# Reordering the start of the attention block: layer-weight loads, table scaling and prologue waits

A Trainium2 kernel in raw Bass, reviewed for correctness before it was run.

## The reference

~~~python
import numpy as np
import jax
import jax.numpy as jnp
def _softmax(x, axis=-1):
    return jax.nn.softmax(x, axis=axis)
def _gelu(x):
    return jax.nn.gelu(x, approximate=True)
def _silu(x):
    return jax.nn.silu(x)
def _sigmoid(x):
    return jax.nn.sigmoid(x)
def _layernorm(x, axis=-1, eps=1e-05):
    m = jnp.mean(x, axis=axis, keepdims=True)
    v = jnp.var(x, axis=axis, keepdims=True)
    return (x - m) / jnp.sqrt(v + eps)
def _scatter_add(tgt, idx, src, axis=0):
    return tgt.at[idx].add(src)
def _segment_sum(src, seg, n):
    return jax.ops.segment_sum(src, seg, n)
kernel_name = 'mk_recurrent_d1_jaxref_r4_60df3b'
def setup_inputs(seed: int=0):
    np.random.seed(seed)
    _w = jnp.asarray
    def _L0_attn_setup():
        import jax, jax.numpy as jnp
        import numpy as np
        def _rope_cos_sin(m, d, dtype=jnp.float32):
            i = jnp.arange(d // 2, dtype=dtype)
            theta = jnp.power(jnp.asarray(10000.0, dtype), -2.0 * (i - 1.0) / d)
            pos = jnp.arange(m, dtype=dtype)
            ang = pos[:, None] * theta[None, :]
            return (jnp.cos(ang), jnp.sin(ang))
        def _rotate(t, cos, sin):
            te = t[..., 0::2]
            to = t[..., 1::2]
            re = te * cos + to * sin
            ro = -te * sin + to * cos
            return jnp.stack((re, ro), axis=-1).reshape(t.shape)
        key = jax.random.key(seed)
        k1, k2, k3, k4 = jax.random.split(key, 4)
        b, m, d = (4, 512, 256)
        scale = 1.0 / np.sqrt(d)
        return {'x': jax.random.normal(k1, (b, m, d), dtype=jnp.float32), 'w_q': jax.random.normal(k2, (d, d), dtype=jnp.float32) * scale, 'w_k': jax.random.normal(k3, (d, d), dtype=jnp.float32) * scale, 'w_v': jax.random.normal(k4, (d, d), dtype=jnp.float32) * scale}
    _L0_attn_in = _L0_attn_setup()
    def _L0_ffn_setup():
        import jax, jax.numpy as jnp
        import numpy as np
        DIM = 256
        DEPTH = 2
        HEADS = 8
        DIM_HEAD = 64
        WINDOW = 128
        INNER = HEADS * DIM_HEAD
        HID = int(DIM * 4 * 2 / 3)
        B, N = (2, 2048)
        QK_SCALE = 8.0
        def shift_token(t):
            t1, t2 = jnp.split(t, 2, axis=-1)
            t2 = jnp.pad(t2, ((0, 0), (1, 0), (0, 0)))[:, :-1]
            return jnp.concatenate([t1, t2], axis=-1)
        def l2norm(t):
            return t / jnp.clip(jnp.linalg.norm(t, axis=-1, keepdims=True), 1e-12)
        def rotate_half(x):
            x1, x2 = jnp.split(x, 2, axis=-1)
            return jnp.concatenate([-x2, x1], axis=-1)
        def rotary_xpos(q, k):
            n = q.shape[-2]
            half_idx = jnp.arange(0, DIM_HEAD, 2, dtype=jnp.float32)
            inv_freq = 1.0 / 10000.0 ** (half_idx / DIM_HEAD)
            t = jnp.arange(n, dtype=jnp.float32)
            freqs = t[:, None] * inv_freq[None, :]
            freqs = jnp.concatenate([freqs, freqs], axis=-1)
            base = (half_idx + 0.4 * DIM_HEAD) / (1.4 * DIM_HEAD)
            power = (t - n // 2) / float(WINDOW // 2)
            scale = base[None, :] ** power[:, None]
            scale = jnp.concatenate([scale, scale], axis=-1)
            cos, sin = (jnp.cos(freqs), jnp.sin(freqs))
            q = q * cos * scale + rotate_half(q) * sin * scale
            k = k * cos / scale + rotate_half(k) * sin / scale
            return (q, k)
        def local_attention(q, k, v):
            b, h, n, d = q.shape
            w = n // WINDOW
            bq = q.reshape(b, h, w, WINDOW, d) * QK_SCALE
            bk = k.reshape(b, h, w, WINDOW, d)
            bv = v.reshape(b, h, w, WINDOW, d)
            def look_around(t):
                p = jnp.pad(t, ((0, 0), (0, 0), (1, 0), (0, 0), (0, 0)))
                return jnp.concatenate([p[:, :, :w], p[:, :, 1:]], axis=3)
            bk, bv = (look_around(bk), look_around(bv))
            bt = jnp.arange(n).reshape(w, WINDOW)
            btp = jnp.pad(bt, ((1, 0), (0, 0)), constant_values=-1)
            btk = jnp.concatenate([btp[:w], btp[1:]], axis=1)
            sim = jnp.einsum('bhwid,bhwjd->bhwij', bq, bk)
            i = bt[:, :, None]
            j = btk[:, None, :]
            mask = (i < j) | (i > j + WINDOW) | (j == -1)
            sim = jnp.where(mask, -jnp.finfo(sim.dtype).max, sim)
            attn = jax.nn.softmax(sim, axis=-1)
            out = jnp.einsum('bhwij,bhwjd->bhwid', attn, bv)
            return out.reshape(b, h, n, d)
        def _layer(x, wqkv, qs, ksc, wo, lg, lb, w1, b1, w2, b2):
            b, n, _ = x.shape
            h = shift_token(x)
            qkv = h @ wqkv
            q, k, v = jnp.split(qkv, 3, axis=-1)
            to_heads = lambda t: t.reshape(b, n, HEADS, DIM_HEAD).transpose(0, 2, 1, 3)
            q, k, v = (to_heads(q), to_heads(k), to_heads(v))
            q = l2norm(q) * qs
            k = l2norm(k) * ksc
            q, k = rotary_xpos(q, k)
            o = local_attention(q, k, v)
            o = o.transpose(0, 2, 1, 3).reshape(b, n, INNER)
            x = x + o @ wo
            h = shift_token(x)
            mu = h.mean(-1, keepdims=True)
            var = h.var(-1, keepdims=True)
            h = (h - mu) / jnp.sqrt(var + 1e-05) * lg + lb
            h = h @ w1 + b1
            a, g = jnp.split(h, 2, axis=-1)
            h = a * jax.nn.gelu(g, approximate=False)
            x = x + h @ w2 + b2
            return x
        key = jax.random.key(seed)
        ks = jax.random.split(key, 6)
        return {'x': jax.random.normal(ks[0], (B, N, DIM), jnp.float32), 'wqkv': jax.random.normal(ks[1], (DEPTH, DIM, 3 * INNER), jnp.float32) * 0.02, 'q_scale': jnp.ones((DEPTH, DIM_HEAD), jnp.float32), 'k_scale': jnp.ones((DEPTH, DIM_HEAD), jnp.float32), 'wo': jax.random.normal(ks[2], (DEPTH, INNER, DIM), jnp.float32) * 0.02, 'ln_g': jnp.ones((DEPTH, DIM), jnp.float32), 'ln_b': jnp.zeros((DEPTH, DIM), jnp.float32), 'w1': jax.random.normal(ks[3], (DEPTH, DIM, 2 * HID), jnp.float32) * 0.02, 'b1': jnp.zeros((DEPTH, 2 * HID), jnp.float32), 'w2': jax.random.normal(ks[4], (DEPTH, HID, DIM), jnp.float32) * 0.02, 'b2': jnp.zeros((DEPTH, DIM), jnp.float32)}
    _L0_ffn_in = _L0_ffn_setup()
    _d = {'L0_attn_x': _L0_attn_in['x'], 'L0_attn_w_q': _L0_attn_in['w_q'], 'L0_attn_w_k': _L0_attn_in['w_k'], 'L0_attn_w_v': _L0_attn_in['w_v'], 'L0_ffn_wqkv': _L0_ffn_in['wqkv'], 'L0_ffn_q_scale': _L0_ffn_in['q_scale'], 'L0_ffn_k_scale': _L0_ffn_in['k_scale'], 'L0_ffn_wo': _L0_ffn_in['wo'], 'L0_ffn_ln_g': _L0_ffn_in['ln_g'], 'L0_ffn_ln_b': _L0_ffn_in['ln_b'], 'L0_ffn_w1': _L0_ffn_in['w1'], 'L0_ffn_b1': _L0_ffn_in['b1'], 'L0_ffn_w2': _L0_ffn_in['w2'], 'L0_ffn_b2': _L0_ffn_in['b2']}
    _x0 = _d['L0_attn_x']
    _d['L0_attn_x'] = jax.random.normal(jax.random.fold_in(jax.random.key(seed), 1), (8, 512, 256), dtype=_x0.dtype)
    del _x0
    return _d
def reference(L0_attn_x, L0_attn_w_q, L0_attn_w_k, L0_attn_w_v, L0_ffn_wqkv, L0_ffn_q_scale, L0_ffn_k_scale, L0_ffn_wo, L0_ffn_ln_g, L0_ffn_ln_b, L0_ffn_w1, L0_ffn_b1, L0_ffn_w2, L0_ffn_b2):
    def _L0_attn_ref(x, w_q, w_k, w_v):
        import jax, jax.numpy as jnp
        import numpy as np
        def _rope_cos_sin(m, d, dtype=jnp.float32):
            i = jnp.arange(d // 2, dtype=dtype)
            theta = jnp.power(jnp.asarray(10000.0, dtype), -2.0 * (i - 1.0) / d)
            pos = jnp.arange(m, dtype=dtype)
            ang = pos[:, None] * theta[None, :]
            return (jnp.cos(ang), jnp.sin(ang))
        def _rotate(t, cos, sin):
            te = t[..., 0::2]
            to = t[..., 1::2]
            re = te * cos + to * sin
            ro = -te * sin + to * cos
            return jnp.stack((re, ro), axis=-1).reshape(t.shape)
        b, m, d = x.shape
        q = jnp.einsum('bmd,ed->bme', x, w_q)
        k = jnp.einsum('bmd,ed->bme', x, w_k)
        v = jnp.einsum('bmd,ed->bme', x, w_v)
        cos, sin = _rope_cos_sin(m, d, x.dtype)
        q_rot = _rotate(q, cos, sin)
        k_rot = _rotate(k, cos, sin)
        scores = jnp.einsum('bqd,bkd->bqk', q_rot, k_rot) / jnp.sqrt(jnp.asarray(d, x.dtype))
        causal = jnp.tril(jnp.ones((m, m), dtype=bool))
        scores = jnp.where(causal[None], scores, jnp.asarray(-jnp.inf, scores.dtype))
        attn = jax.nn.softmax(scores, axis=-1)
        return jnp.einsum('bqk,bkd->bqd', attn, v)
    def _L0_ffn_ref(x, wqkv, q_scale, k_scale, wo, ln_g, ln_b, w1, b1, w2, b2):
        import jax, jax.numpy as jnp
        import numpy as np
        DIM = 256
        DEPTH = 2
        HEADS = 8
        DIM_HEAD = 64
        WINDOW = 128
        INNER = HEADS * DIM_HEAD
        HID = int(DIM * 4 * 2 / 3)
        B, N = (2, 2048)
        QK_SCALE = 8.0
        def shift_token(t):
            t1, t2 = jnp.split(t, 2, axis=-1)
            t2 = jnp.pad(t2, ((0, 0), (1, 0), (0, 0)))[:, :-1]
            return jnp.concatenate([t1, t2], axis=-1)
        def l2norm(t):
            return t / jnp.clip(jnp.linalg.norm(t, axis=-1, keepdims=True), 1e-12)
        def rotate_half(x):
            x1, x2 = jnp.split(x, 2, axis=-1)
            return jnp.concatenate([-x2, x1], axis=-1)
        def rotary_xpos(q, k):
            n = q.shape[-2]
            half_idx = jnp.arange(0, DIM_HEAD, 2, dtype=jnp.float32)
            inv_freq = 1.0 / 10000.0 ** (half_idx / DIM_HEAD)
            t = jnp.arange(n, dtype=jnp.float32)
            freqs = t[:, None] * inv_freq[None, :]
            freqs = jnp.concatenate([freqs, freqs], axis=-1)
            base = (half_idx + 0.4 * DIM_HEAD) / (1.4 * DIM_HEAD)
            power = (t - n // 2) / float(WINDOW // 2)
            scale = base[None, :] ** power[:, None]
            scale = jnp.concatenate([scale, scale], axis=-1)
            cos, sin = (jnp.cos(freqs), jnp.sin(freqs))
            q = q * cos * scale + rotate_half(q) * sin * scale
            k = k * cos / scale + rotate_half(k) * sin / scale
            return (q, k)
        def local_attention(q, k, v):
            b, h, n, d = q.shape
            w = n // WINDOW
            bq = q.reshape(b, h, w, WINDOW, d) * QK_SCALE
            bk = k.reshape(b, h, w, WINDOW, d)
            bv = v.reshape(b, h, w, WINDOW, d)
            def look_around(t):
                p = jnp.pad(t, ((0, 0), (0, 0), (1, 0), (0, 0), (0, 0)))
                return jnp.concatenate([p[:, :, :w], p[:, :, 1:]], axis=3)
            bk, bv = (look_around(bk), look_around(bv))
            bt = jnp.arange(n).reshape(w, WINDOW)
            btp = jnp.pad(bt, ((1, 0), (0, 0)), constant_values=-1)
            btk = jnp.concatenate([btp[:w], btp[1:]], axis=1)
            sim = jnp.einsum('bhwid,bhwjd->bhwij', bq, bk)
            i = bt[:, :, None]
            j = btk[:, None, :]
            mask = (i < j) | (i > j + WINDOW) | (j == -1)
            sim = jnp.where(mask, -jnp.finfo(sim.dtype).max, sim)
            attn = jax.nn.softmax(sim, axis=-1)
            out = jnp.einsum('bhwij,bhwjd->bhwid', attn, bv)
            return out.reshape(b, h, n, d)
        def _layer(x, wqkv, qs, ksc, wo, lg, lb, w1, b1, w2, b2):
            b, n, _ = x.shape
            h = shift_token(x)
            qkv = h @ wqkv
            q, k, v = jnp.split(qkv, 3, axis=-1)
            to_heads = lambda t: t.reshape(b, n, HEADS, DIM_HEAD).transpose(0, 2, 1, 3)
            q, k, v = (to_heads(q), to_heads(k), to_heads(v))
            q = l2norm(q) * qs
            k = l2norm(k) * ksc
            q, k = rotary_xpos(q, k)
            o = local_attention(q, k, v)
            o = o.transpose(0, 2, 1, 3).reshape(b, n, INNER)
            x = x + o @ wo
            h = shift_token(x)
            mu = h.mean(-1, keepdims=True)
            var = h.var(-1, keepdims=True)
            h = (h - mu) / jnp.sqrt(var + 1e-05) * lg + lb
            h = h @ w1 + b1
            a, g = jnp.split(h, 2, axis=-1)
            h = a * jax.nn.gelu(g, approximate=False)
            x = x + h @ w2 + b2
            return x
        for l in range(DEPTH):
            x = _layer(x, wqkv[l], q_scale[l], k_scale[l], wo[l], ln_g[l], ln_b[l], w1[l], b1[l], w2[l], b2[l])
        return x
    x = L0_attn_x
    xn = _layernorm(x, axis=-1)
    s = _L0_attn_ref(xn, L0_attn_w_q, L0_attn_w_k, L0_attn_w_v)
    g = _silu(_L0_ffn_ref(xn, L0_ffn_wqkv, L0_ffn_q_scale, L0_ffn_k_scale, L0_ffn_wo, L0_ffn_ln_g, L0_ffn_ln_b, L0_ffn_w1, L0_ffn_b1, L0_ffn_w2, L0_ffn_b2))
    x = x + s * g
    return x
_drawn_inputs = setup_inputs
def setup_inputs(seed=0):
    import zlib
    import numpy as np
    out = dict(_drawn_inputs(seed))
    spreads = {'L0_ffn_q_scale': (1.0, 0.6),
     'L0_ffn_k_scale': (1.0, 0.6),
     'L0_ffn_ln_g': (1.0, 0.6),
     'L0_ffn_ln_b': (0.0, 0.8),
     'L0_ffn_b1': (0.0, 0.8),
     'L0_ffn_b2': (0.0, 2.0)}
    factors = {'L0_ffn_wqkv': 7.236, 'L0_ffn_wo': 7.031, 'L0_ffn_w1': 8.0, 'L0_ffn_w2': 8.0}
    for name, (base, spread) in spreads.items():
        noise = np.random.default_rng([zlib.crc32(name.encode()), seed]).standard_normal(out[name].shape)
        drawn = base * np.exp(spread * noise) if base else spread * noise
        out[name] = jnp.asarray(drawn.astype(out[name].dtype))
    for name, factor in factors.items():
        out[name] = (out[name] * factor).astype(out[name].dtype)
    return out
~~~

## The kernel before

This version passed the check below.

Parts that the change does not touch are left out, as marked.

~~~python
from contextlib import ExitStack
import numpy as np
import concourse.bass as bass
from concourse import mybir
ALU = mybir.AluOpType
ACT = mybir.ActivationFunctionType
AX = mybir.AxisListType
F32 = mybir.dt.float32
F32R = mybir.dt.float32r
BF16 = mybir.dt.bfloat16
P = 128
B, N, D = 8, 512, 256
TT = N // P
KD = D // P
HEADS, DH = 8, 64
INNER = HEADS * DH
HID = int(D * 4 * 2 / 3)
HFULL = HID // P
HREM = HID - HFULL * P
HT = HFULL + 1
W1T = 2 * HFULL + 1
GATE0 = 64
LAYERS = 2
PAIRS = HEADS // 2
UNITS = 2 * PAIRS
QK_SCALE = 8.0
EPS = 1e-5
XW = 2 * (N + 4)
X1 = N + 4
NLE = "natural_log_exp_and_others"
SILU = "silu_and_others"
# ... lines 32 to 44 left out
class Weights:
    def __init__(self, ctx, nc, io):
        def sb(name, shape, dt=F32):
            return ctx.enter_context(nc.sbuf_tensor("w_" + name, shape, dt))
# ... lines 49 to 70 left out
        self.S = {n: ctx.enter_context(nc.semaphore("w_" + n)) for n in names}
    def load_wqkv(self, sp, layer, stage):
        for k in range(KD):
            sp.dma_start(stage[:, k, :], self.io["wqkv"][layer, k * P:(k + 1) * P]).then_inc(self.S[f"wq_in{k}"], 16)
    def load_w1(self, sp, layer, stage):
        w1 = self.io["w1"][layer].rearrange("(k p) n -> p k n", p=P)
        sp.wait_ge(self.S["w1pad"], layer + 1)
        for s in range(2):
            sp.dma_start(stage[:, :, s * HFULL * P:(s + 1) * HFULL * P], w1[:, :, s * HID:s * HID + HFULL * P]).then_inc(self.S["w1_in"], 16)
            c = 2 * HFULL * P + s * GATE0
            sp.dma_start(stage[:, :, c:c + HREM], w1[:, :, s * HID + HFULL * P:(s + 1) * HID]).then_inc(self.S["w1_in"], 16)
    def load_wo(self, sp, layer):
        sp.dma_start(self.wo_raw[:, :, :], self.io["wo"][layer].rearrange("(k p) n -> p k n", p=P)).then_inc(self.S["wo_in"], 16)
    def load_w2(self, sp, layer):
        sp.dma_start(self.w2_raw[:, 0:HFULL, :], self.io["w2"][layer, 0:HFULL * P].rearrange("(k p) n -> p k n", p=P)).then_inc(self.S["w2_in"], 16)
        sp.dma_start(self.w2_raw[0:HREM, HFULL, :], self.io["w2"][layer, HFULL * P:HID]).then_inc(self.S["w2_in"], 16)
    def load_small(self, sp, scl, scls):
        io, small = self.io, self.S["small"]
        sp.dma_start(self.maskT[:, :], io["fmask"]).then_inc(small, 16)
        sp.wait_ge(self.S["b1pad"], 1)
        for l in range(LAYERS):
            sp.dma_start(self.cosT[:, l], io["fcos"]).then_inc(small, 16)
            sp.dma_start(self.sinT[:, l], io["fsin"]).then_inc(small, 16)
            for j, n in enumerate(("q_scale", "k_scale")):
                row = io[n][l:l + 1, :]
                sp.dma_start(scl[:, l, j, :], row.broadcast_to([P, DH])).then_inc(small, 16)
                for s in range(2):
                    sp.dma_start(scls[:, l, j, s * DH // 2:(s + 1) * DH // 2],
                                 row[:, (1 - s) * DH // 2:(2 - s) * DH // 2].broadcast_to([P, DH // 2])).then_inc(small, 16)
            for dst, n in ((self.gcol, "ln_g"), (self.bcol, "ln_b"), (self.b2col, "b2")):
                sp.dma_start(dst[:, l, :], io[n][l].rearrange("(k p) -> p k", p=P), allow_slow_non_contiguous=True).then_inc(small, 16)
            b1 = io["b1"][l]
            for s in range(2):
                full = b1[s * HID:s * HID + HFULL * P].rearrange("(j p) -> p j", p=P)
                sp.dma_start(self.b1raw[:, l, s * HFULL:(s + 1) * HFULL], full, allow_slow_non_contiguous=True).then_inc(small, 16)
                rest = b1[s * HID + HFULL * P:(s + 1) * HID].rearrange("(p j) -> p j", j=1)
                sp.dma_start(self.b1raw[s * GATE0:s * GATE0 + HREM, l, 2 * HFULL:W1T], rest, allow_slow_non_contiguous=True).then_inc(small, 16)
    SMALL = 16 * (1 + LAYERS * (2 + 2 * 3 + 3 + 4))
    def high_wqkv(self, act, layer, stage, k):
        act.wait_ge(self.S[f"wq_in{k}"], 16 * (layer + 1))
        act.activation(self.wq_hi[:, k, :], stage[:, k, :], ACT.Copy).then_inc(self.S["wq_hi"], 1)
    def high_w1(self, act, layer, stage, k):
        act.wait_ge(self.S["w1_in"], 64 * (layer + 1))
        act.wait_ge(self.S["small"], self.SMALL)
        act.activation(self.w1_hi[:, k, :], stage[:, k, :], ACT.Copy, scale=self.gcol[:, layer, k:k + 1]).then_inc(self.S["w1_hi"], 1)
    def low_wqkv(self, dve, layer, stage, k):
        dve.wait_ge(self.S["wq_hi"], KD * layer + k + 1)
        dve.tensor_tensor(self.wq_lo[:, k, :], stage[:, k, :], self.wq_hi[:, k, :].bitcast(F32), ALU.subtract).then_inc(self.S["wq_lo"], 1)
    def low_w1(self, dve, layer, stage, k):
        dve.wait_ge(self.S["w1_hi"], KD * layer + k + 1)
        dve.scalar_tensor_tensor(out=self.w1_lo[:, k, :], in0=stage[:, k, :], scalar=self.gcol[:, layer, k:k + 1],
                                 in1=self.w1_hi[:, k, :].bitcast(F32), op0=ALU.mult, op1=ALU.subtract).then_inc(self.S["w1_lo"], 1)
    def high_wo(self, act, layer):
        act.wait_ge(self.S["wo_in"], 16 * (layer + 1))
# ... lines 125 to 140 left out
    def b1_products(self, pe, layer, stage, ps):
        pe.wait_ge(self.S["w1_in"], 64 * (layer + 1))
        pe.wait_ge(self.S["small"], self.SMALL)
        for j in range(W1T):
            for k in range(KD):
# ... lines 146 to 150 left out
def attention_block(nc, outer, io, W, xT, ident, identb, ones, epsc):
    ctx = ExitStack()
    with ctx:
        def sb(name, shape, dt=F32):
            return ctx.enter_context(nc.sbuf_tensor(name, shape, dt))
        def pb(name):
            return ctx.enter_context(nc.psum_tensor(name, [P, 512], F32))
        def sem(name):
            return outer.enter_context(nc.semaphore("a_" + name))
        QKW = 2 * D
        stage_q = sb("aw_stage", [P, KD, 3 * INNER])
        wraw = stage_q[:, 0, :].rearrange("p (k n) -> p k n", k=3 * KD)
        whi = sb("aw_hi", [P, KD, 3 * D], F32R)
        wlo = sb("aw_lo", [P, KD, 3 * D], F32R)
        tables = sb("a_tables", [P, 3 * TT * D])
        cosT, sinT, x_in = (tables[:, j * TT * D:(j + 1) * TT * D].rearrange("p (t d) -> p t d", t=TT) for j in range(3))
        stage1 = tables[:, 0:KD * W1T * P].rearrange("p (k n) -> p k n", k=KD)
        scl = sb("a_scl", [P, LAYERS, 2, DH])
        scls = sb("a_scls", [P, LAYERS, 2, DH])
        maskT = sb("a_mask", [P, N], BF16)
        stats = sb("a_stats", [P, TT, 6])
# ... lines 172 to 181 left out
        V = sb("a_v", [P, TT, D])
        QK = sb("a_qk", [P, 2 * KD, N])
        Pr = sb("a_p", [P, TT, N])
        PT = sb("a_pt", [P, TT, N])
# ... lines 186 to 188 left out
        O = sb("a_o", [P, TT, D])
        ring = [pb("a_ring0"), pb("a_ring1")]
        psT = pb("a_psT")
        psS = [pb("a_psS0"), pb("a_psS1")]
        psP = [pb("a_psP0"), pb("a_psP1")]
        psO = pb("a_psO")
        w_bank = (ring[0], ring[1], psT)
        qkT_bank = (psT, psP[0])
        names = ("id_in id_bf consts w_in c_in w_tr w_hi w_lo x_in0 bn agg lnv rstd xn xT_ps xT_hi xT_sb xT_lo "
                 "proj_ps proj_sb t2_done t1_done rot_done qkT_ps qkT_sb s_ps m_bias exp_done "
                 "rinv_done pT_ps pT_sb o_ps o_sb out_dma").split()
        S = {n: sem(n) for n in names}
        block = ctx.enter_context(nc.Block())
        x_v = io["x"].rearrange("b (t p) d -> b p t d", p=P)
        s_v = io["s"].rearrange("b (t p) d -> b p t d", p=P)
        w_scale = (1.0 / 16, 1.0, 1.0)
        assert D == 256
        TILES = 2 * TT
        def pipeline(e, step):
            step(0, True, False)
            with e.Fori(1, B - 1) as i:
                step(i, True, True)
            step(B - 1, True, True)
            step(B, False, True)
        def has_next(i, front):
            return front and not (isinstance(i, int) and i == B - 1)
        WS = W.S
        @block.sync
        def _(sp):
            sp.dma_start(x_in[:, :, :], x_v[0]).then_inc(S["x_in0"], 16)
            for j, w in enumerate(("wq", "wk", "wv")):
                if j == 0:
                    sp.dma_start(ident[:, :], io["ident"]).then_inc(S["id_in"], 16)
                sp.dma_start(wraw[:, KD * j:KD * (j + 1), :], io[w].rearrange("(k p) d -> p k d", p=P)).then_inc(S["w_in"], 16)
            sp.dma_start(cosT[:, :, :], io["acos"]).then_inc(S["c_in"], 16)
            sp.dma_start(sinT[:, :, :], io["asin"]).then_inc(S["c_in"], 16)
            sp.dma_start(maskT[:, :], io["amask"]).then_inc(S["c_in"], 16)
            W.load_small(sp, scl, scls)
            W.load_wo(sp, 0)
            sp.wait_ge(WS["w2pad"], 1)
            W.load_w2(sp, 0)
            sp.wait_ge(S["w_tr"], 3)
            W.load_wqkv(sp, 0, stage_q)
            def step(i, front, back):
                if has_next(i, front):
                    ge(sp, S["xn"], i + 1)
                    sp.dma_start(at(x_in[:, :, :].unsqueeze(1), 0), x_v[bass.ds(i + 1, 1)].rearrange("b p t d -> p b t d")).then_inc(S["x_in0"], 16)
                if back:
                    ge(sp, S["o_sb"], TT * i)
                    sp.dma_start(s_v[bass.ds(i - 1, 1)].rearrange("b p t d -> p b t d"), O[:, :, :].unsqueeze(1)).then_inc(S["out_dma"], 16)
                if isinstance(i, int) and i == B - 1:
                    W.load_w1(sp, 0, stage1)
            pipeline(sp, step)
            sp.wait_ge(S["out_dma"], 16 * (B + 1))
        @block.gpsimd
        def _(pool):
            pool.wait_ge(S["c_in"], 48)
            pool.wait_ge(WS["small"], W.SMALL)
            for l in range(LAYERS):
                for tab, s in ((W.cosT, scl), (W.sinT, scls)):
                    rows = tab[:, l].rearrange("p t j d -> p t (j d)")
                    pool.tensor_tensor(rows, rows, s[:, l].rearrange("p j d -> p (j d)").unsqueeze(1).broadcast_to([P, TT, 2 * DH]), ALU.mult).then_inc(WS["tabs"], 1)
            def step(i, front, back):
                if front:
                    for t in range(TT):
                        ge(pool, S["proj_sb"], TILES * i + t + 1)
                        ge(pool, S["rot_done"], TT * i + t - 1)
                        src = raw[:, t % 2, :].rearrange("p (q c s) -> p q c s", q=2, s=2)
                        dst = t2[:, t % 2, :].rearrange("p (q c s) -> p q c s", q=2, s=2)
                        tab = sinT[:, t, :].rearrange("p (c s) -> p c s", s=2).unsqueeze(1).broadcast_to([P, 2, D // 2, 2])
                        pool.tensor_tensor(dst[:, :, :, 0], src[:, :, :, 1], tab[:, :, :, 0], ALU.mult).then_inc(S["t2_done"], 1)
                        pool.tensor_tensor(dst[:, :, :, 1], src[:, :, :, 0], tab[:, :, :, 1], ALU.mult).then_inc(S["t2_done"], 1)
            pipeline(pool, step)
        @block.scalar
        def _(act):
            act.preload_act_table_set(NLE)
            def proj(i, t):
                n = TILES * i + t
                ge(act, S["proj_ps"], n + 1)
                if t < TT:
                    ge(act, S["rot_done"], TT * i + t - 1)
                    act.activation(raw[:, t % 2, :], ring[t % 2][:, :], ACT.Copy).then_inc(S["proj_sb"], 1)
                else:
                    act.activation(V[:, t - TT, :], ring[t % 2][:, 0:D], ACT.Copy).then_inc(S["proj_sb"], 1)
            def norm(i):
                ge(act, S["agg"], i + 1)
                act.activation(lnv[:, :], mv[:, :, 1], ACT.Ln, bias=epsc[:, 0:1]).then_inc(S["lnv"], 1)
                ge(act, S["lnv"], i + 1)
                act.activation(rstd[:, :], lnv[:, :], ACT.Exp, scale=-0.5).then_inc(S["rstd"], 1)
            def high(i):
                ge(act, S["xT_ps"], i + 1)
                for k in (1, 0):
                    act.activation(hhi[:, k, :], ring[k][:, :], ACT.Copy).then_inc(S["xT_hi"], 1)
            def copy_x(i):
                ge(act, S["xT_lo"], KD * i + 1)
                act.activation(xT[:, bass.ds(i, 1), X1:X1 + N], ring[1][:, :].unsqueeze(1), ACT.Copy).then_inc(S["xT_sb"], 1)
            def softmax(i, t):
                w = (t + 1) * P
                ge(act, S["m_bias"], TT * (i - 1) + t + 1)
                act.activation(Pr[:, t, 0:w], psS[t % 2][:, 0:w], ACT.Exp, bias=nb[:, t:t + 1],
                               accum_out=sums[:, t:t + 1]).then_inc(S["exp_done"], 1)
            def out(i, t):
                ge(act, S["o_ps"], TT * (i - 1) + t + 1)
                ge(act, S["rinv_done"], TT * (i - 1) + t + 1)
                if t == 0:
                    ge(act, S["out_dma"], 16 * i)
                act.activation(O[:, t, :], psO[:, 0:D], ACT.Copy, scale=rinv[:, t:t + 1]).then_inc(S["o_sb"], 1)
            def qk_evac(i, t):
                ge(act, S["qkT_ps"], TT * i + t + 1)
                act.activation(QK[:, :, t * P:(t + 1) * P], qkT_bank[t % 2][:, :].rearrange("p (a c) -> p a c", c=P), ACT.Copy).then_inc(S["qkT_sb"], 1)
            def step(i, front, back):
                if front:
                    high(i)
                if back:
                    softmax(i, 0)
                if front:
                    copy_x(i)
                if back:
                    softmax(i, 1)
                if not front:
                    W.high_wqkv(act, 0, stage_q, 0)
                if back:
                    softmax(i, 2)
                if front:
                    proj(i, 0)
                if back:
                    out(i, 0)
                if has_next(i, front):
                    norm(i + 1)
                if not front:
                    W.high_wqkv(act, 0, stage_q, 1)
                if back:
                    softmax(i, 3)
                if front:
                    proj(i, 1)
                if back:
                    out(i, 1)
                if front:
                    proj(i, 2)
                if back:
                    out(i, 2)
                if front:
                    proj(i, 3)
                if back:
                    out(i, 3)
                if not front:
                    for k in range(KD):
                        W.high_w1(act, 0, stage1, k)
                    W.high_wo(act, 0)
                    W.high_w2(act, 0)
                if front:
                    qk_evac(i, 0)
                    qk_evac(i, 1)
                    proj(i, TT)
                    qk_evac(i, 2)
                    proj(i, TT + 1)
                    qk_evac(i, 3)
                    proj(i, TT + 2)
                    proj(i, TT + 3)
            act.wait_ge(S["consts"], 1)
            norm(0)
            for j in range(3):
                act.wait_ge(S["w_tr"], j + 1)
                act.activation(whi[:, :, j * D:(j + 1) * D], w_bank[j][:, :].rearrange("p (k o) -> p k o", k=KD), ACT.Copy,
                               scale=w_scale[j]).then_inc(S["w_hi"], 1)
            pipeline(act, step)
        @block.vector
        def _(dve):
            dve.memset(epsc[:, :], EPS).then_inc(S["consts"], 1)
            dve.memset(ones[:, :], 1.0 / D)
            dve.memset(xT[:, :, X1 - 1], 0.0)
            dve.memset(W.b1raw[:, :, :], 0.0).then_inc(WS["b1pad"], 1)
            dve.memset(W.w2_raw[:, HFULL, :], 0.0).then_inc(WS["w2pad"], 1)
            dve.memset(spare[:, :], 0.0).then_inc(S["out_dma"], 16)
            dve.wait_ge(S["c_in"], 48)
            def statistics(i):
                ge(dve, S["x_in0"], 16 * (i + 1))
                for t in range(TT):
                    dve.bn_stats(stats[:, t, :], x_in[:, t, :]).then_inc(S["bn"], 1)
            def moments(i):
                ge(dve, S["bn"], TT * (i + 1))
                dve.memset(spare[:, :], 0.0)
                for t in range(TT):
                    last = dve.bn_aggr(mv[:, t, :], stats[:, t, :])
                last.then_inc(S["agg"], 1)
            def normal(i):
                ge(dve, S["rstd"], i + 1)
                for t in range(TT):
                    last = dve.tensor_scalar(xn[:, t, :], x_in[:, t, :], mv[:, t, 0:1], rstd[:, t:t + 1], ALU.subtract, ALU.mult)
                last.then_inc(S["xn"], 1)
            def low(i):
                ge(dve, S["xT_ps"], i + 1)
                for k in (1, 0):
                    ge(dve, S["xT_hi"], KD * i + KD - k)
                    dve.tensor_tensor(hlo[:, k, :], ring[k][:, :], hhi[:, k, :].bitcast(F32), ALU.subtract).then_inc(S["xT_lo"], 1)
                dve.tensor_copy(xT[:, bass.ds(i, 1), 0:N], ring[0][:, :].unsqueeze(1)).then_inc(S["xT_sb"], 1)
            def rotate(i, t):
                ge(dve, S["proj_sb"], TILES * i + t + 1)
                r = rot[:, t, :].rearrange("p (q d) -> p q d", q=2)
                tab = cosT[:, t, :].unsqueeze(1).broadcast_to([P, 2, D])
                dve.tensor_tensor(r, raw[:, t % 2, :].rearrange("p (q d) -> p q d", q=2), tab, ALU.mult).then_inc(S["t1_done"], 1)
                ge(dve, S["t1_done"], TT * i + t + 1)
                ge(dve, S["t2_done"], 2 * (TT * i + t + 1))
                dve.tensor_tensor(rot[:, t, :], rot[:, t, :], t2[:, t % 2, :], ALU.add).then_inc(S["rot_done"], 1)
            def maxima(i, t):
                n = TT * (i - 1) + t + 1
                ge(dve, S["s_ps"], n)
                dve.tensor_reduce(nb[:, t:t + 1], psS[t % 2][:, 0:(t + 1) * P], AX.X, ALU.max, negate=True).then_inc(S["m_bias"], 1)
            def inverse(i, t):
                ge(dve, S["exp_done"], TT * (i - 1) + t + 1)
                dve.reciprocal(rinv[:, t:t + 1], sums[:, t:t + 1]).then_inc(S["rinv_done"], 1)
            def p_copy(i, t):
                w = (t + 1) * P
                ge(dve, S["pT_ps"], TT * (i - 1) + t + 1)
                dve.tensor_copy(PT[:, t, 0:w], psP[t % 2][:, 0:w]).then_inc(S["pT_sb"], 1)
            def step(i, front, back):
                if back:
                    maxima(i, 0)
                if front:
                    low(i)
                else:
                    dve.wait_ge(S["rot_done"], TT * B)
                    dve.wait_ge(S["xn"], B)
                    dve.wait_ge(S["t2_done"], 2 * TT * B)
                    dve.memset(stage1[:, :, 2 * HFULL * P:], 0.0).then_inc(WS["w1pad"], 1)
                if back:
                    maxima(i, 1)
                    inverse(i, 0)
# ... lines 417 to 422 left out
                    moments(i + 1)
                if front:
                    rotate(i, 0)
                if back:
                    inverse(i, 2)
                    maxima(i, 3)
                if has_next(i, front):
                    normal(i + 1)
                if back:
                    p_copy(i, 2)
                if front:
                    rotate(i, 1)
                if back:
                    inverse(i, 3)
                    p_copy(i, 3)
                if not front:
                    for k in range(KD):
                        W.low_wqkv(dve, 0, stage_q, k)
                    for k in range(KD):
                        W.low_w1(dve, 0, stage1, k)
                    W.low_wo(dve, 0)
                    W.low_w2(dve, 0)
                    W.b1_columns(dve, 0, psT)
                if front:
                    rotate(i, 2)
                    rotate(i, 3)
            statistics(0)
            moments(0)
            normal(0)
            dve.wait_ge(S["id_in"], 16)
            dve.tensor_copy(identb[:, :], ident[:, :]).then_inc(S["id_bf"], 1)
            for j in range(3):
                dve.wait_ge(S["w_hi"], j + 1)
                part = slice(j * D, (j + 1) * D)
                dve.scalar_tensor_tensor(out=wlo[:, :, part], in0=w_bank[j][:, :].rearrange("p (k o) -> p k o", k=KD), scalar=w_scale[j],
                                         in1=whi[:, :, part].bitcast(F32), op0=ALU.mult, op1=ALU.subtract).then_inc(S["w_lo"], 1)
            pipeline(dve, step)
        @block.tensor
        def _(pe):
            pe.wait_ge(S["id_in"], 16)
            pe.wait_ge(S["w_in"], 48)
            for j in range(3):
                for k in range(KD):
                    for o in range(KD):
                        last = pe.transpose(w_bank[j][:, k * D + o * P:k * D + (o + 1) * P],
                                            wraw[:, KD * j + o, k * P:(k + 1) * P], ident[:, :])
                last.then_inc(S["w_tr"], 1)
            pe.wait_ge(S["id_bf"], 1)
            pe.wait_ge(S["w_lo"], 3)
            def x_transposes(i):
                ge(pe, S["xn"], i + 1)
                for k in range(KD):
                    ge(pe, S["proj_sb"], TILES * i + k - 1 if not isinstance(i, int) or i else 0)
                    for t in range(TT):
                        last = pe.transpose(ring[k][:, t * P:(t + 1) * P], xn[:, t, k * P:(k + 1) * P], ident[:, :])
                last.then_inc(S["xT_ps"], 1)
            def project(i, t):
                c0, w = (0, QKW) if t < TT else (QKW, D)
                tok = slice((t % TT) * P, (t % TT + 1) * P)
                if t < 2:
                    ge(pe, S["xT_lo"], KD * (i + 1))
                    ge(pe, S["xT_sb"], KD * (i + 1))
                else:
                    ge(pe, S["proj_sb"], TILES * i + t - 1)
                m = 0
                for k in range(KD):
                    for a, w_ in ((hhi, whi), (hhi, wlo), (hlo, whi)):
                        last = pe.matmul(ring[t % 2][:, 0:w], a[:, k, tok], w_[:, k, c0:c0 + w], start=(m == 0), stop=(m == 3 * KD - 1))
                        m += 1
                last.then_inc(S["proj_ps"], 1)
            def qk_transposes(i, t):
                ge(pe, S["rot_done"], TT * i + t + 1)
                if t >= 2:
                    ge(pe, S["qkT_sb"], TT * i + t - 1)
                for a in range(2 * KD):
                    last = pe.transpose(qkT_bank[t % 2][:, a * P:(a + 1) * P], rot[:, t, a * P:(a + 1) * P], ident[:, :])
                last.then_inc(S["qkT_ps"], 1)
            def scores(i, t):
                w = (t + 1) * P
# ... lines 502 to 514 left out
            def values(i, t):
# ... lines 516 to 521 left out
                last.then_inc(S["o_ps"], 1)
            def step(i, front, back):
                if front:
                    x_transposes(i)
                if back:
                    scores(i, 0)
                    scores(i, 1)
                    scores(i, 2)
                    p_transposes(i, 0)
                if front:
                    project(i, 0)
                if back:
                    p_transposes(i, 1)
                    values(i, 0)
                    scores(i, 3)
                if front:
                    project(i, 1)
                if back:
                    p_transposes(i, 2)
                    values(i, 1)
                if front:
                    project(i, 2)
                if back:
                    p_transposes(i, 3)
                    values(i, 2)
                if front:
                    project(i, 3)
                if back:
                    values(i, 3)
                if not front:
# ... lines 552 to 562 left out
def layers_block(nc, outer, io, W, xT, ident, identb, ones, epsc):
    ctx, stack = ExitStack(), ExitStack()
    with ctx, stack:
        def sb(name, shape, dt=F32):
            return ctx.enter_context(nc.sbuf_tensor("l_" + name, shape, dt))
        def pb(name, n=1):
            return ctx.enter_context(nc.psum_tensor("l_" + name, [P, 512 * n], F32))
        def sem(name):
            return outer.enter_context(nc.semaphore("l_" + name))
        QKW = 2 * INNER
# ... lines 573 to 586 left out
        PT = rot[:, 0:2, :]
# ... lines 588 to 604 left out
        QT = part(1, 2).rearrange("p (b c) -> p b c", b=INNER // P)
        stage = att[:, 1, 3 * QKW:3 * QKW + KD * 3 * INNER].rearrange("p (k n) -> p k n", k=KD)
        KT = part(0, 2).rearrange("p (b c) -> p b c", b=INNER // P)
        V = part(0, 3).rearrange("p (t c) -> p t c", t=TT)
# ... lines 609 to 625 left out
        S = {n: sem(n) for n in names}
        WS = W.S
# ... lines 628 to 645 left out
        def _(sp):
# ... lines 647 to 652 left out
            W.load_w2(sp, 1)
            sp.wait_ge(S["wo_ps"], LAYERS * B)
            for b in range(B):
                for j, n in enumerate(("x", "s")):
# ... lines 657 to 667 left out
        @block.gpsimd
        def _(pool):
            def add(i, t):
                n = TT * i + t + 1
                ge(pool, S["turned"], 2 * n)
                pool.tensor_tensor(rot[:, t, :], rot[:, t, :], t2[t % 2], ALU.add).then_inc(S["added"], 1)
            def scale(i, t):
                n = TT * i + t + 1
                ge(pool, S["added"], n)
                ge(pool, S["rn_done"], n)
                r = heads_of(rot[:, t, :], 2 * HEADS)
                pool.tensor_tensor(r, r, along(rn[:, t, :], DH), ALU.mult).then_inc(S["rot_done"], 1)
            def low(b, n):
                ge(pool, S["h_hi"], n)
                pool.tensor_tensor(hlo[:, :, :], h_view(xT, b), hhi[:, :, :].bitcast(F32), ALU.subtract).then_inc(S["h_lo"], 1)
            def u_low(i, j, attn):
                rows = P if j < HFULL else HREM
                ge(pool, S["u_hi"], HT * (i - 1) + j + 1)
                pool.tensor_tensor(U_lo[0:rows, j, :], gate_of(j, attn)[0:rows, :], U_hi[0:rows, j, :].bitcast(F32), ALU.subtract).then_inc(S["u_lo"], 1)
            def step(i, la, lf, last=False):
                attn, ffn = la is not None, lf is not None
                def low_f():
                    ge(pool, S["f_hi"], i)
                    pool.tensor_tensor(flo[:, :, :], dF, fhi[:, :, :].bitcast(F32), ALU.subtract).then_inc(S["f_lo"], 1)
                if attn:
                    add(i, 0)
# ... lines 694 to 707 left out
                if attn:
                    for u in range(UNITS):
                        ge(pool, S["rinv_done"], UNITS * i + u + 1)
                        inv = rinv[:, u % 3, :]
                        if u % 2:
                            pr = Pr[u % 3].rearrange("p (g c) -> p g c", g=4)
                            pool.tensor_tensor(pr, pr, along(inv, 2 * P), ALU.mult).then_inc(S["p_done"], 1)
                        else:
                            pr = Pr[u % 3].rearrange("p (h c) -> p h c", h=2)
                            inv = inv.rearrange("p (h t) -> p h t", h=2)
                            pool.tensor_tensor(pr[:, :, P:2 * P], pr[:, :, P:2 * P], inv[:, :, 0:1].broadcast_to([P, 2, P]), ALU.mult)
                            pool.tensor_tensor(pr[:, :, 2 * P:], pr[:, :, 2 * P:], inv[:, :, 1:2].broadcast_to([P, 2, 2 * P]), ALU.mult).then_inc(S["p_done"], 1)
            low(0, 1)
            pipeline(pool, step)
        @block.scalar
        def _(act):
# ... lines 724 to 759 left out
            def u_high(i, j, attn):
                rows = P if j < HFULL else HREM
                ge(act, S["u_done"], HT * (i - 1) + j + 1)
                act.activation(U_hi[0:rows, j, :], gate_of(j, attn)[0:rows, :], ACT.Copy).then_inc(S["u_hi"], 1)
            def p_evac(i, u):
                ge(act, S["pT_ps"], UNITS * i + u + 1)
# ... lines 766 to 864 left out
        def _(dve):
# ... lines 866 to 870 left out
            def rotate(i, t, l, between=None):
# ... lines 872 to 885 left out
                if between:
                    between()
                dve.tensor_reduce(ssq[:, t, 0, :], sq[t % 2].rearrange("p (h d) -> p h d", d=DH), AX.X, ALU.add).then_inc(S["ssq_done"], 1)
                ge(dve, S["ssq_done"], n + 1)
                dve.tensor_reduce(lnq[:, t, :], ssq[:, t].rearrange("p a c -> p c a"), AX.X, ALU.max).then_inc(S["clamped"], 1)
            def gated(i, j, l, attn):
# ... lines 892 to 894 left out
                if j < HFULL:
                    dve.scalar_tensor_tensor(out=u, in0=value, scalar=b1col[:, l, j:j + 1], in1=u,
                                             op0=ALU.add, op1=ALU.mult).then_inc(S["u_done"], 1)
                else:
                    dve.scalar_tensor_tensor(out=u[0:HREM, :], in0=gate[0:HREM, :], scalar=b1col[0:HREM, l, 2 * HFULL:W1T],
                                             in1=u[0:HREM, :], op0=ALU.add, op1=ALU.mult).then_inc(S["u_done"], 1)
            def u_low(i, j, attn):
                rows = P if j < HFULL else HREM
                ge(dve, S["u_hi"], HT * (i - 1) + j + 1)
                dve.tensor_tensor(U_lo[0:rows, j, :], gate_of(j, attn)[0:rows, :], U_hi[0:rows, j, :].bitcast(F32), ALU.subtract).then_inc(S["u_lo"], 1)
            def add_ffn(i, c, l):
                ge(dve, S["w2_ps"], KD * (i - 1) + c + 1)
# ... lines 907 to 909 left out
            def combine(b, few=slice(0, KD)):
# ... lines 911 to 914 left out
                x, s = (xs[:, j, b].rearrange("p t (k d) -> p k t d", k=KD)[:, few] for j in range(2))
                dve.tensor_tensor(g, g, s, ALU.mult).then_inc(S["prod_done"], 1)
                ge(dve, S["prod_done"], n)
                dve.tensor_tensor(x, g, x, ALU.add).then_inc(S["sum_done"], 1)
# ... lines 919 to 942 left out
            def step(i, la, lf, last=False):
# ... lines 944 to 999 left out
                if turn:
                    ge(dve, S["u_done"], HT * i)
                    dve.memset(stage1[:, :, 2 * HFULL * P:], 0.0).then_inc(WS["w1pad"], 1)
                    W.low_wo(dve, 1)
                if attn:
# ... lines 1005 to 1028 left out
                if attn:
                    ge(dve, S["wo_ps"], i + 1)
                    for k in range(KD):
                        xk = xT[:, bass.ds(i - B * la, 1), k * X1:k * X1 + N]
                        dve.tensor_tensor(xk, xk, psF[:, k * N:(k + 1) * N].unsqueeze(1), ALU.add).then_inc(S["x_attn"], 1)
                    if turn:
                        W.b1_columns(dve, 1, psS[:, N:2 * N])
                    ge(dve, S["x_attn"], KD * (i + 1))
                    h = h_view(xT, i - B * la)
                    dve.tensor_tensor(rstdF[:, :].unsqueeze(1), h[:, 0:1, :], h[:, 1:2, :], ALU.add).then_inc(S["h_sum"], 1)
                    dve.tensor_scalar(dF, h, 1.0, None, ALU.mult).then_inc(S["h_ready"], 1)
            pipeline(dve, step)
        @block.tensor
        def _(pe):
# ... lines 1043 to 1157 left out
            def step(i, la, lf, last=False):
# ... lines 1159 to 1179 left out
                if turn:
                    pe.wait_ge(WS["wq_lo"], KD * LAYERS)
                if attn:
                    project(i, 0)
# ... lines 1184 to 1205 left out
                if attn:
# ... lines 1207 to 1224 left out
                    if turn:
                        pe.wait_ge(WS["wo_lo"], LAYERS)
                    output(i, range(0, 1))
                    values(i, PAIRS - 1, ffn)
                    output(i, range(1, PAIRS))
                    if turn:
                        pe.wait_ge(WS["w1_lo"], KD * LAYERS)
                        pe.wait_ge(WS["w2_lo"], LAYERS)
            pe.wait_ge(WS["wq_lo"], KD)
            pe.wait_ge(WS["w1_lo"], KD)
            pe.wait_ge(WS["wo_lo"], 1)
            pe.wait_ge(WS["w2_lo"], 1)
            pipeline(pe, step)
        stack.close()
def build(nc, io):
    with ExitStack() as ctx:
        xT = ctx.enter_context(nc.sbuf_tensor("xT", [P, B, XW], F32))
        ident = ctx.enter_context(nc.sbuf_tensor("ident", [P, P], F32))
        identb = ctx.enter_context(nc.sbuf_tensor("identb", [P, P], BF16))
        ones = ctx.enter_context(nc.sbuf_tensor("ones", [P, P], F32))
        epsc = ctx.enter_context(nc.sbuf_tensor("eps", [P, 1], F32))
        W = Weights(ctx, nc, io)
        attention_block(nc, ctx, io, W, xT, ident, identb, ones, epsc)
        layers_block(nc, ctx, io, W, xT, ident, identb, ones, epsc)
def shape_constants():
# ... lines 1250 to 1268 left out
    fsin = np.stack([f(-QK_SCALE) * (s * xs * sign), s / xs * sign], axis=1)
    def rows(a):
        return np.ascontiguousarray(a.reshape(TT, P, *a.shape[1:]).swapaxes(0, 1).astype(f))
    q, k = np.arange(P)[:, None], np.arange(P)[None, :]
# ... lines 1273 to 1278 left out
NAMES = dict(x="L0_attn_x", wq="L0_attn_w_q", wk="L0_attn_w_k", wv="L0_attn_w_v", wqkv="L0_ffn_wqkv", q_scale="L0_ffn_q_scale",
             k_scale="L0_ffn_k_scale", wo="L0_ffn_wo", ln_g="L0_ffn_ln_g", ln_b="L0_ffn_ln_b", w1="L0_ffn_w1", b1="L0_ffn_b1",
             w2="L0_ffn_w2", b2="L0_ffn_b2")
def kernel(**inputs):
# ... lines 1283 to 1292 left out
    for key, a in arrays.items():
        io[key[3:]] = nc.dram_tensor(key, a.shape, mybir.dt.from_np(a.dtype), kind="ExternalInput").ap()
    io["s"] = nc.dram_tensor("scratch_s", (B, N, D), F32, kind="Internal").ap()
    io["out"] = nc.dram_tensor("out_dram", (B, N, D), F32, kind="ExternalOutput").ap()
# ... lines 1297 to 1300 left out
~~~

## The change

The attention block should reach its first projection sooner. Loads and table products that only the later layers need are taken out of the prologue: the sync engine issues them in the pipeline's first trip, after the next input load, and GpSimd scales the rotary tables in the last trip. The vector engine waits for the attention tables only just before the pipeline. The tensor engine transposes each of the three projection weights as its own load arrives, instead of waiting for all three.

~~~diff
--- before.py
+++ after.py
@@ -222,18 +222,21 @@
                 sp.dma_start(wraw[:, KD * j:KD * (j + 1), :], io[w].rearrange("(k p) d -> p k d", p=P)).then_inc(S["w_in"], 16)
             sp.dma_start(cosT[:, :, :], io["acos"]).then_inc(S["c_in"], 16)
             sp.dma_start(sinT[:, :, :], io["asin"]).then_inc(S["c_in"], 16)
             sp.dma_start(maskT[:, :], io["amask"]).then_inc(S["c_in"], 16)
-            W.load_small(sp, scl, scls)
-            W.load_wo(sp, 0)
-            sp.wait_ge(WS["w2pad"], 1)
-            W.load_w2(sp, 0)
-            sp.wait_ge(S["w_tr"], 3)
-            W.load_wqkv(sp, 0, stage_q)
+            def layer_weights():
+                W.load_small(sp, scl, scls)
+                W.load_wo(sp, 0)
+                sp.wait_ge(WS["w2pad"], 1)
+                W.load_w2(sp, 0)
+                sp.wait_ge(S["w_tr"], 3)
+                W.load_wqkv(sp, 0, stage_q)
             def step(i, front, back):
                 if has_next(i, front):
                     ge(sp, S["xn"], i + 1)
                     sp.dma_start(at(x_in[:, :, :].unsqueeze(1), 0), x_v[bass.ds(i + 1, 1)].rearrange("b p t d -> p b t d")).then_inc(S["x_in0"], 16)
+                if not back:
+                    layer_weights()
                 if back:
                     ge(sp, S["o_sb"], TT * i)
                     sp.dma_start(s_v[bass.ds(i - 1, 1)].rearrange("b p t d -> p b t d"), O[:, :, :].unsqueeze(1)).then_inc(S["out_dma"], 16)
                 if isinstance(i, int) and i == B - 1:
@@ -242,13 +245,14 @@
             sp.wait_ge(S["out_dma"], 16 * (B + 1))
         @block.gpsimd
         def _(pool):
             pool.wait_ge(S["c_in"], 48)
-            pool.wait_ge(WS["small"], W.SMALL)
-            for l in range(LAYERS):
-                for tab, s in ((W.cosT, scl), (W.sinT, scls)):
-                    rows = tab[:, l].rearrange("p t j d -> p t (j d)")
-                    pool.tensor_tensor(rows, rows, s[:, l].rearrange("p j d -> p (j d)").unsqueeze(1).broadcast_to([P, TT, 2 * DH]), ALU.mult).then_inc(WS["tabs"], 1)
+            def layer_tables():
+                pool.wait_ge(WS["small"], W.SMALL)
+                for l in range(LAYERS):
+                    for tab, s in ((W.cosT, scl), (W.sinT, scls)):
+                        rows = tab[:, l].rearrange("p t j d -> p t (j d)")
+                        pool.tensor_tensor(rows, rows, s[:, l].rearrange("p j d -> p (j d)").unsqueeze(1).broadcast_to([P, TT, 2 * DH]), ALU.mult).then_inc(WS["tabs"], 1)
             def step(i, front, back):
                 if front:
                     for t in range(TT):
                         ge(pool, S["proj_sb"], TILES * i + t + 1)
@@ -257,8 +261,10 @@
                         dst = t2[:, t % 2, :].rearrange("p (q c s) -> p q c s", q=2, s=2)
                         tab = sinT[:, t, :].rearrange("p (c s) -> p c s", s=2).unsqueeze(1).broadcast_to([P, 2, D // 2, 2])
                         pool.tensor_tensor(dst[:, :, :, 0], src[:, :, :, 1], tab[:, :, :, 0], ALU.mult).then_inc(S["t2_done"], 1)
                         pool.tensor_tensor(dst[:, :, :, 1], src[:, :, :, 0], tab[:, :, :, 1], ALU.mult).then_inc(S["t2_done"], 1)
+                else:
+                    layer_tables()
             pipeline(pool, step)
         @block.scalar
         def _(act):
             act.preload_act_table_set(NLE)
@@ -359,9 +365,8 @@
             dve.memset(xT[:, :, X1 - 1], 0.0)
             dve.memset(W.b1raw[:, :, :], 0.0).then_inc(WS["b1pad"], 1)
             dve.memset(W.w2_raw[:, HFULL, :], 0.0).then_inc(WS["w2pad"], 1)
             dve.memset(spare[:, :], 0.0).then_inc(S["out_dma"], 16)
-            dve.wait_ge(S["c_in"], 48)
             def statistics(i):
                 ge(dve, S["x_in0"], 16 * (i + 1))
                 for t in range(TT):
                     dve.bn_stats(stats[:, t, :], x_in[:, t, :]).then_inc(S["bn"], 1)
@@ -455,14 +460,15 @@
                 dve.wait_ge(S["w_hi"], j + 1)
                 part = slice(j * D, (j + 1) * D)
                 dve.scalar_tensor_tensor(out=wlo[:, :, part], in0=w_bank[j][:, :].rearrange("p (k o) -> p k o", k=KD), scalar=w_scale[j],
                                          in1=whi[:, :, part].bitcast(F32), op0=ALU.mult, op1=ALU.subtract).then_inc(S["w_lo"], 1)
+            dve.wait_ge(S["c_in"], 48)
             pipeline(dve, step)
         @block.tensor
         def _(pe):
             pe.wait_ge(S["id_in"], 16)
-            pe.wait_ge(S["w_in"], 48)
             for j in range(3):
+                pe.wait_ge(S["w_in"], 16 * (j + 1))
                 for k in range(KD):
                     for o in range(KD):
                         last = pe.transpose(w_bank[j][:, k * D + o * P:k * D + (o + 1) * P],
                                             wraw[:, KD * j + o, k * P:(k + 1) * P], ident[:, :])
~~~

## The check

The check is the build for the chip, then a run in the instruction-level simulator with its race detector on. The run must end, and the outputs must be finite and agree with the reference within bounds. The ways it can end:

A. it passes
B. a data race: two accesses to the same memory (SBUF, PSUM or DRAM) that nothing orders, a PSUM bank conflict among them
C. a semaphore race: a wait that different increments can meet, or an increment or clear that is not ordered with a wait and can change what the wait sees
D. deadlock or hang: instructions wait on each other for ever, whether the build finds the cycle, the simulator stops, or the run times out
E. NaN or inf turns up in an output or on the way
F. wrong values: finite, but they differ from the reference by more than the check allows
G. a read of memory that was never written or still holds another tile's data, or an access out of bounds
H. the build refuses the kernel: no space, an operand or instruction that the hardware rules do not allow, or a check of the builder such as low-precision accumulation
I. the chip stops the program with an error

## The review, before the run

**Weight loads and the transposes (least trust).** Three DMAs, for wq, wk and wv, are issued back to back on sync. Each ends in `.then_inc(S["w_in"], 16)`, and nothing on sync waits between them.

Before the change, PE waited for 48, the sum of all three, so the order of completion did not matter. Now it runs `pe.wait_ge(S["w_in"], 16 * (j + 1))`, with thresholds 16, 32 and 48.

The Trainium skill's page "DMA: Bandwidth & Descriptors" says a DMA's 16 is made of separate increments from engines that finish independently. It also says that completion is not FIFO per issuing engine. Each of these loads has 128 partitions outermost, so it uses 16 engines.

The value 16 can therefore be 10 from wq plus 6 from wk. PE would then transpose `wraw[:, KD * j + o, ...]` while part of wq is still in flight. The value 32 can likewise include increments from wv. Only 48 identifies its increments.

The ident load ahead of wq has its own semaphore, and PE's wait on `id_in` says nothing about wq. No other wait orders wq's landing before the j=0 transposes.

The older code avoids this pattern. `load_wqkv` uses `wq_in{k}`, one semaphore per piece, because `high_wqkv` consumes the pieces separately. `w1_in` carries four DMAs and is awaited at 64 per layer; `c_in` and `small` are awaited at their totals. A race detector should report the wait at 16 as ambiguous, even if simulated timing delivers the right bytes.

**Vector wait on `c_in`, moved behind the `w_lo` work.** The prologue reads `x_in` (ordered by `x_in0`), `ident` (`id_in`), `w_bank` and `whi` (`w_hi`). None of these comes from `c_in`.

PE used to inherit `c_in` through `w_lo`, and it needs it for the mask. It now inherits it through `rot_done`: `rotate` runs after the moved wait, and `qk_transposes` waits `rot_done` before any scores of that sequence. Safe. GpSimd still waits for 48 itself.

**Layer weights in step 0.** `if not back` holds only for `step(0, True, False)`, so the loads are issued once.
- Sync first waits `xn` ≥ 1, which needs `norm(0)` and `normal(0)`. Neither depends on the layer weights, so there is no cycle.
- `b1pad` and `w2pad` are incremented early on vector.
- `w_tr` ≥ 3 still precedes `load_wqkv`, which overwrites `wraw` inside `stage_q`. The third transpose group follows the wait for 48, so all three old writes have landed by then.

**Input load.** The load of x[1] still follows `xn` ≥ 1. Its `x_in0` counts are unchanged, with one DMA in flight at a time.

**Table products.** `else: layer_tables()` runs only in `step(B, False, True)`, so `tabs` still receives 4 increments. GpSimd's early `small` wait used to reach vector through `t2_done`.
- `high_w1` and `b1_products` wait for `small` directly.
- `low_w1` inherits it through `w1_hi`.
- `scl` and `scls` stay allocated until the block ends.

**Stage reuse.** `stage1` spans 2·11·128 = 2816 of the 3072 columns of `tables`. The pad memset still waits `rot_done`, `xn` and `t2_done`. The deferred products use `W.cosT`, `W.sinT`, `scl` and `scls`, which are not in `tables`.

**PSUM.** The j-th transpose group, its ACT copy and its vector subtraction use one bank per j, with `w_tr` and `w_hi` unchanged. No new bank sharing appears.

**Shapes, dtypes, numerics.** No operand or arithmetic changes, so build refusal and a pure numeric error are unlikely.

A 12%, B 9%, C 74%, D 2%, E 0.5%, F 1%, G 1%, H 0.4%, I 0.1%.

Forecast: C.

## The result

The version failed with a semaphore race.

~~~text
SemaphoreRace: PE (I-784) waits for semaphore $123 a_w_in >= 16, which can be met by SP (I-56) (incremented it to 16) and also by SP (I-58) (incremented it to 48): on hardware the wait may pass after either.
~~~

## The repair

A later version passed the same check. Against the failing version:

~~~diff
--- before.py
+++ after.py
@@ -188,19 +188,19 @@
         rinv = sb("a_rinv", [P, TT])
         O = sb("a_o", [P, TT, D])
         ring = [pb("a_ring0"), pb("a_ring1")]
         psT = pb("a_psT")
         psS = [pb("a_psS0"), pb("a_psS1")]
         psP = [pb("a_psP0"), pb("a_psP1")]
         psO = pb("a_psO")
         w_bank = (ring[0], ring[1], psT)
         qkT_bank = (psT, psP[0])
-        names = ("id_in id_bf consts w_in c_in w_tr w_hi w_lo x_in0 bn agg lnv rstd xn xT_ps xT_hi xT_sb xT_lo "
+        names = ("id_in id_bf consts w_in0 w_in1 w_in2 c_in w_tr w_hi w_lo x_in0 bn agg lnv rstd xn xT_ps xT_hi xT_sb xT_lo "
                  "proj_ps proj_sb t2_done t1_done rot_done qkT_ps qkT_sb s_ps m_bias exp_done "
                  "rinv_done pT_ps pT_sb o_ps o_sb out_dma").split()
         S = {n: sem(n) for n in names}
         block = ctx.enter_context(nc.Block())
         x_v = io["x"].rearrange("b (t p) d -> b p t d", p=P)
         s_v = io["s"].rearrange("b (t p) d -> b p t d", p=P)
         w_scale = (1.0 / 16, 1.0, 1.0)
         assert D == 256
         TILES = 2 * TT
@@ -213,19 +213,19 @@
         def has_next(i, front):
             return front and not (isinstance(i, int) and i == B - 1)
         WS = W.S
         @block.sync
         def _(sp):
             sp.dma_start(x_in[:, :, :], x_v[0]).then_inc(S["x_in0"], 16)
             for j, w in enumerate(("wq", "wk", "wv")):
                 if j == 0:
                     sp.dma_start(ident[:, :], io["ident"]).then_inc(S["id_in"], 16)
-                sp.dma_start(wraw[:, KD * j:KD * (j + 1), :], io[w].rearrange("(k p) d -> p k d", p=P)).then_inc(S["w_in"], 16)
+                sp.dma_start(wraw[:, KD * j:KD * (j + 1), :], io[w].rearrange("(k p) d -> p k d", p=P)).then_inc(S[f"w_in{j}"], 16)
             sp.dma_start(cosT[:, :, :], io["acos"]).then_inc(S["c_in"], 16)
             sp.dma_start(sinT[:, :, :], io["asin"]).then_inc(S["c_in"], 16)
             sp.dma_start(maskT[:, :], io["amask"]).then_inc(S["c_in"], 16)
             def layer_weights():
                 W.load_small(sp, scl, scls)
                 W.load_wo(sp, 0)
                 sp.wait_ge(WS["w2pad"], 1)
                 W.load_w2(sp, 0)
                 sp.wait_ge(S["w_tr"], 3)
@@ -461,19 +461,19 @@
                 part = slice(j * D, (j + 1) * D)
                 dve.scalar_tensor_tensor(out=wlo[:, :, part], in0=w_bank[j][:, :].rearrange("p (k o) -> p k o", k=KD), scalar=w_scale[j],
                                          in1=whi[:, :, part].bitcast(F32), op0=ALU.mult, op1=ALU.subtract).then_inc(S["w_lo"], 1)
             dve.wait_ge(S["c_in"], 48)
             pipeline(dve, step)
         @block.tensor
         def _(pe):
             pe.wait_ge(S["id_in"], 16)
             for j in range(3):
-                pe.wait_ge(S["w_in"], 16 * (j + 1))
+                pe.wait_ge(S[f"w_in{j}"], 16)
                 for k in range(KD):
                     for o in range(KD):
                         last = pe.transpose(w_bank[j][:, k * D + o * P:k * D + (o + 1) * P],
                                             wraw[:, KD * j + o, k * P:(k + 1) * P], ident[:, :])
                 last.then_inc(S["w_tr"], 1)
             pe.wait_ge(S["id_bf"], 1)
             pe.wait_ge(S["w_lo"], 3)
             def x_transposes(i):
                 ge(pe, S["xn"], i + 1)
~~~

## Why

The fault is one semaphore shared by three loads and read at its partial sums. Sync issues the wq, wk and wv loads in one loop. Each ends in `.then_inc(S["w_in"], 16)`, and sync waits for none of them before issuing the next. The loads may therefore finish in any order, and their increments add into one count.

Before the change, the tensor engine read that count only at its total, `pe.wait_ge(S["w_in"], 48)`. Three loads of 16 make 48, so the total could be reached only when all three had finished, in whatever order. That version passed.

The change moved the wait into the transpose loop as `pe.wait_ge(S["w_in"], 16 * (j + 1))`, which gives thresholds of 16, 32 and 48. The threshold 16 occurs only at j = 0, so the wait in the message is the one before the transposes of wq.

That wait is meant to say that wq has landed, but the count does not say whose 16 it holds. The message reports that two different sync increments can meet the wait. One took the count to 16 in the simulated order, and the other took it to 48. Nothing orders the second after the wait, so the wait does not identify one load.

By the same arithmetic the wait for 32 is ambiguous too: two of the three loads, or parts of all three, can make 32. The message does not mention it. The wait for 48 remains sound.

The repair replaces `w_in` with `w_in0 w_in1 w_in2`. Load j now increments `S[f"w_in{j}"]`, and the tensor engine waits with `pe.wait_ge(S[f"w_in{j}"], 16)`. Each semaphore receives exactly one load's 16 in the block, so 16 can only mean that load is complete.

This cures the fault rather than quieting the check, because the wait now names the bytes that the transposes read. It also keeps the aim of the change, since each weight is still transposed as soon as its own load arrives. After j = 2 all three loads have been awaited, so `sp.wait_ge(S["w_tr"], 3)` still guards the reuse of `stage_q`.

The rest of the change has nothing to do with the failure:
- `layer_weights()` in the first trip,
- `layer_tables()` in the last trip,
- the vector engine's later `dve.wait_ge(S["c_in"], 48)`.

All three stand unaltered in the repaired version, which passed.

Returning to a single wait for 48 before the loop, with the rest of the change kept, should also remove the message, but it would give up the early start (not run).

The evidence does not settle whether any transpose in the failing simulation actually read bytes that had not landed. The tool reported the ambiguous wait and no wrong value. It also does not say which of the three weights belongs to which instruction number.

## On a chip

It could do harm on a chip: the Trainium skill's page "DMA: Bandwidth & Descriptors" says that two DMAs in flight on one semaphore can fill the count before the earlier one has landed, and reports stale partitions read that way on trn2. Here the first transposes could take parts of `wraw` that wq has not yet filled, and the wrong projection weights would then serve every trip. This kernel's failing version was not run on a chip.

## The review in hindsight

The review was right in letter and in cause. The deciding step was to ask what the value 16 stands for when three unordered loads feed one count: "The value 16 can therefore be 10 from wq plus 6 from wk", followed by "Only 48 identifies its increments."

It also compared the new wait with the kernel's own habits. `wq_in{k}` gives each separately consumed piece its own semaphore, while `w1_in` is awaited at the 64 of each layer's four loads, and `c_in` and `small` at their totals. That comparison already pointed to the form the repair took.

It predicted a report on the wait at 16 even if the simulated timing delivered the right bytes, and that is the wait the tool named. The places it closed as safe, among them the moved `c_in` wait, the deferred loads and the table products, are unchanged in the version that passed.

## What to carry to other kernels

When a wait for the total of several DMAs is split into waits for partial sums, ask which increments can make up each sum. If the DMAs are in flight together on one semaphore, only the full total identifies them. Give each piece that is consumed separately its own semaphore, even when all the DMAs are issued in order from one engine, because issue order is not completion order.
